# A change to a kernel

A Trainium2 kernel in raw Bass. Each change is traced through the code before it is run; then its result is given, and at the end why.

## The inputs

The reference program's inputs, by name, type and shape:

~~~text
x: float32 [4, 256, 128]
ctx_1024: float32 [4, 1601, 128]
mask_Bx1xSxS2_ff0: float32 [4, 1, 256, 1601]
L0_xattn_Wq: float32 [128, 128]
L0_xattn_bq: float32 [128]
L0_xattn_Wk: float32 [128, 128]
L0_xattn_bk: float32 [128]
L0_xattn_Wv: float32 [128, 128]
L0_xattn_bv: float32 [128]
L0_xattn_Wo: float32 [128, 128]
L0_xattn_bo: float32 [128]
L0_ffn_Wp: float32 [128, 128]
L0_ffn_sim_matrix: float32 [8, 128]
L0_ffn_temperature: float32 []
L0_ffn_W1: float32 [8, 128, 512]
L0_ffn_b1: float32 [8, 512]
L0_ffn_W2: float32 [8, 512, 128]
L0_ffn_b2: float32 [8, 128]
~~~

## The kernel

This version passes the check below. Parts that the changes do not touch are left out, as marked.

~~~python
from contextlib import ExitStack
import concourse.bass as bass
from concourse import mybir
ALU = mybir.AluOpType
ACT = mybir.ActivationFunctionType
AX_X = mybir.AxisListType.X
F32 = mybir.dt.float32
BF16 = mybir.dt.bfloat16
U32 = mybir.dt.uint32
P = 128
LN_EPS = 1e-5
L2_EPS = 1e-12
MASK_SCALE = -1e9
SUM_FLOOR = 1e-36
SUM_LEAST, SUM_MOST = 1e-25, 1e30
PARTS = 3
TERMS = [(0, 0), (0, 1), (0, 2), (1, 0), (1, 1), (2, 0)]
UP_SLOTS = [14, 15, 15, 16, 17, 18, 19, 20]
GELU_SLOTS = [21, 47]
DVE_PARTS = (0,)
CHOOSE_SLOTS = [18, 19]
WEIGH_SLOT = 21
MIXED_SLOTS = [24, 25, 26, 28, 29, 30, 31, 32, 33, 34, 35, 36, 37, 38, 40, 41]
DOWN_SLOTS = [49, 50, 51, 52, 54, 55, 56, 57]
LAG = 2
def layer(nc, x, ctx_kv, mask, Wq, bq, Wk, bk, Wv, bv, Wo, bo, Wp, sim, temp, W1, b1, W2, b2, out):
    B, S, D = x.shape
    KV = ctx_kv.shape[1]
    E, _, F = W1.shape
    H = 16
    HD = D // H
    HG = 4
    PAIRS = H // 2
    PR = 2 * HD
    CROW = len(TERMS) * PR
    KROWS = CROW + PARTS
    NCH = -(-KV // P)
    KEYS = [min(P, KV - c * P) for c in range(NCH)]
    SLOTS = HG * NCH
    TT = S // P
    NT = B * TT
    FC = F // P
    EF = E * FC
    GW = D + E
    INV_SQRT_D = float(D) ** -0.5
    BANK = 512
    NK4 = -(-NCH // 4)
    NM2 = -(-NCH // 2)
    MB = 3
    before = [("bias", 0, 0)] + [("ctxT", 0, i) for i in range(NK4)] + [("kT", 0, i) for i in range(NK4)] + \
        [("xnT0", 0, i) for i in range(NT // 4)] + [("q", 0, i) for i in range(B * S // BANK)] + \
        [("shift", 0, 0)] + [("v", 0, i) for i in range(NK4)] + [("maskT", 0, i) for i in range(MB)]
    first_batch = [(i, "maskT", 0, MB + i) for i in range(NM2 - MB)] + \
        [(27, "simT", 0, 0), (29, "WpT", 0, 0), (32, "WpSim", 0, 0)]
    during = [(0, "maskT", 0, 5), (1, "v", 0, 2), (2, "maskT", 0, 6), (3, "v", 0, 3), (4, "oT", -1, 3), (5, "ctxT", 1, 0), (6, "onT", -1, 0),
              (7, "ctxT", 1, 1), (8, "wo", -1, 0), (9, "ctxT", 1, 2), (10, "ctxT", 1, 3),
              (12, "xnT", -1, 0), (14, "gate", -1, 0), (21, "kT", 1, 0), (22, "kT", 1, 1), (22, "kT", 1, 2), (23, "kT", 1, 3),
              (25, "combT", -1, 0), (18, "oT", 0, 0), (27, "b2", -1, 0), (29, "shift", 1, 0), (31, "oT", 0, 1),
              (42, "maskT", 1, 0), (43, "oT", 0, 2), (44, "maskT", 1, 1), (46, "maskT", 1, 2),
              (47, "v", 1, 0), (48, "maskT", 1, 3), (50, "maskT", 1, 4), (51, "v", 1, 1)]
    after = [("oT", B - 1, 3), ("verdict", 0, 0), ("onT", B - 1, 0), ("wo", B - 1, 0), ("xnT", B - 1, 0), ("gate", B - 1, 0),
             ("combT", B - 1, 0), ("b2", B - 1, 0)]
    SCALAR_KINDS = ("ctxT", "kT", "maskT", "onT")
    def by_act(step):
        return step[0] in SCALAR_KINDS and not (step[0] == "kT" and step[1] > 0)
    HALF = E // 2
    UPE = FC // 2
    slot_of = {}
    first_half = [("up", 0, e, i) for e in range(HALF) for i in range(UPE)]
    mixed = [("down", 0, 0, t) for t in range(TT)]
    for e in range(HALF):
        if e + 1 < HALF:
            mixed += [("down", 0, e + 1, t) for t in range(TT)]
        mixed += [("up", 1, e, i) for i in range(UPE)]
    last_half = [("down", 1, e, t) for e in range(HALF) for t in range(TT)]
    for units, slots in ((first_half, UP_SLOTS), (mixed, MIXED_SLOTS), (last_half, DOWN_SLOTS)):
        slot_of.update(zip(units, slots, strict=True))
    order = first_half + mixed + last_half
    place = {unit: n for n, unit in enumerate(order)}
    def units_in(b, slot):
        return [(b - 1 - late, unit) for late in (1, 0) if b - 1 - late >= 0
                for unit in order if slot_of[unit] == slot + late * SLOTS]
    reader = ["down" if u[0] == "down" else "pre_dve" if u[3] in DVE_PARTS else "pre_act" for u in order]
    read_with = [sum(r == reader[n] for r in reader[:n + 1]) for n in range(len(order))]
    per_batch = {r: reader.count(r) for r in ("down", "pre_dve", "pre_act")}
    def read_count(b, unit):
        return b * per_batch[reader[place[unit]]] + read_with[place[unit]]
    b2_slot = next(slot for slot, kind, _, _ in during if kind == "b2")
    downs_before_b2 = sum(u[0] == "down" and slot_of[u] < b2_slot for u in order)
    late_units = [u for u in order if slot_of[u] >= SLOTS]
    UNITS, DOWNS = len(order), per_batch["down"]
    with ExitStack() as ctx:
        def sb(name, shape, dt=F32):
            return ctx.enter_context(nc.sbuf_tensor(name, shape, dt))
        def psum(name, shape):
            return ctx.enter_context(nc.psum_tensor(name, shape, F32))
        xs = sb("xs", [P, NT, D])
        ctx_nat = sb("ctx_nat", [P, NCH, D])
        mask_nat = sb("mask_nat", [P, MB, TT, 2 * P])
        maskT = sb("maskT", [P, NCH, S])
        ctxT = sb("ctxT", [P, KV])
        kT = sb("kT", [P, KV])
        kpart = [sb(f"kpart{i}", [P, KV], BF16) for i in range(PARTS)]
        kstack_flat = sb("kstack", [KROWS, PAIRS * KV], BF16)
        kstack = kstack_flat[:, :].rearrange("r (p k) -> r p k", p=PAIRS)
        qstack = sb("qstack", [KROWS, B, PAIRS, 2, S], BF16)
        vals = sb("vals", [P, NCH, H, HD + 1])
        masked = sb("masked", [P, 2, 4 * S])
        probs = sb("probs", [P, 2, 4 * S])
        w1 = sb("w1", [P, E, F])
        w2 = sb("w2", [P, EF, D])
        wq, wk, wv, wp = (sb(n, [P, D]) for n in ("wq", "wk", "wv", "wp"))
        wo = sb("wo", [P, D])
        bv_all, bo_all = sb("bv_all", [P, D]), sb("bo_all", [P, D])
        bias_rows = sb("bias_rows", [EF + 2, D])
        bias_cols = sb("bias_cols", [P, EF + 2])
        b2_rows = sb("b2_rows", [E, D])
        sim_rows = sb("sim_rows", [E, D])
        simT = sb("simT", [P, E])
        tiny = sb("tiny", [P, 16])
        wg = sb("wg", [P, GW])
        ident = sb("ident", [P, P])
        blk = sb("blk", [P, H])
# ... lines 124 to 133 left out
        ub = sb("ub", [P, S])
        shift = sb("shift", [H, S])
        shift_part = [sb(f"shift_part{i}", [H, S], BF16) for i in range(PARTS)]
        osum = sb("osum", [P, S])
        onat = sb("onat", [P, TT, H, HD])
        onT = sb("onT", [P, S])
        xn2 = sb("xn2", [P, TT, D])
        xn2T = sb("xn2T", [P, S])
# ... lines 142 to 154 left out
        hot = sb("hot", [P, E])
        combT = sb("combT", [E, S])
        inverses = sb("inverses", [P, B * HG, TT, 4])
        fine = sb("fine", [P, 2])
        verdict = sb("verdict", [1, 4], mybir.dt.int32)
        top_score = sb("top_score", [P, 2, 8])
        top_rows = sb("top_rows", [P, 4 * S])
        hid = sb("hid", [P, HALF * FC, S])
        flat = hid[:, :, :].rearrange("p a s -> p (a s)")
        xn1 = flat[:, 0:NT * D]
# ... lines 165 to 176 left out
        def bank_of(n):
            return free[n % len(free)] if n < len(before) else misc
        def used_before(n):
            if n < len(before):
                return n - len(free) if n >= len(free) else None
            return n - 1
        def attempt(ctx, exact):
            steps = list(before)
            at_slot = {(b, slot): [] for b in range(B) for slot in range(SLOTS)}
            for b in range(B):
                own = {(kind, b + rel, part) for _, kind, rel, part in first_batch} if b == 0 else set()
                planned = (first_batch if b == 0 else []) + [s for s in during if (s[1], b + s[2], s[3]) not in own]
                if exact:
                    planned = [(0 if s[1] == "maskT" and s[2] == 0 else s[0],) + s[1:] for s in planned]
                for slot, kind, rel, part in sorted(planned):
                    if 0 <= b + rel < B and (kind, b + rel, part) not in before:
                        at_slot[b, slot].append((len(steps), kind, b + rel, part))
                        steps.append((kind, b + rel, part))
            first_after = len(steps)
            steps += after
            number = {s: n for n, s in enumerate(steps)}
            by_scalar = [sum(map(by_act, steps[:n + 1])) for n in range(len(steps))]
            by_vector = [n + 1 - by_scalar[n] for n in range(len(steps))]
            def sem(name):
                return ctx.enter_context(nc.semaphore(name + ("_exact" if exact else "")))
# ... lines 202 to 249 left out
            def wait_for_pre(engine, b, unit):
                engine.wait_ge(ffn_full, b * UNITS + place[unit] + 1)
                _, h, e, _ = unit
                if h == 1:
                    engine.wait_ge(ffn_full, b * UNITS + place["down", 0, e, TT - 1] + 1)
                elif b > 0:
                    engine.wait_ge(ffn_full, (b - 1) * UNITS + place["down", 1, e, TT - 1] + 1)
            def rows(a, rep):
                return bass.AP(a.tensor, a.offset, [[0, rep]] + [list(d) for d in a.ap])
            @block.sync
            def _(sp):
                def load_ctx(b):
                    full = (NCH - 1) * P
                    if b > 0:
                        sp.wait_ge(misc_full, number["ctxT", b - 1, NK4 - 1] + 1)
                    sp.dma_start(ctx_nat[:, 0:NCH - 1, :],
                                 ctx_kv[b, 0:full, :].rearrange("(c p) d -> p c d", p=P)).then_inc(ctx_in, 16)
                    sp.dma_start(ctx_nat[0:KEYS[-1], NCH - 1, :], ctx_kv[b, full:KV, :]).then_inc(ctx_in, 16)
                def load_mask(b, i0, i1):
                    for i in range(i0, i1):
                        n = b * NM2 + i
                        if n >= MB:
                            sp.wait_ge(misc_full, number["maskT", (n - MB) // NM2, (n - MB) % NM2] + 1)
                        k0, k1 = 2 * i * P, min(2 * (i + 1) * P, KV)
                        sp.dma_start(mask_nat[:, n % MB, :, 0:k1 - k0],
                                     mask[b, 0].rearrange("(t p) k -> p t k", p=P)[:, :, k0:k1]).then_inc(mask_in[n % MB], 16)
                def stack_keys(b, hg):
                    sp.wait_ge(ksplit_done, b + 1)
                    if b > 0:
                        sp.wait_ge(scored, (b - 1) * SLOTS + (hg + 1) * NCH)
                    for pair in (2 * hg, 2 * hg + 1):
                        for t, (kp, _) in enumerate(TERMS):
                            sp.dma_start(kstack[t * PR:(t + 1) * PR, pair, :],
                                         kpart[kp][pair * PR:(pair + 1) * PR, :]).then_inc(ks_in[hg], 16)
                def place_shift(b):
                    sp.wait_ge(shift_ready, b + 1)
                    for i in range(PARTS):
                        sp.dma_start(qstack[CROW + i:CROW + i + 1, b].rearrange("o p a s -> o (p a) s"),
                                     shift_part[i][:, :]).then_inc(shift_in, 16)
# ... lines 289 to 301 left out
                for b in range(B):
                    if b == 0:
                        sp.dma_start(w1[:, :, :], W1.rearrange("e d f -> d e f")).then_inc(w1_in, 16)
                        for hg in range(HG):
                            sp.wait_ge(qs_in[hg], 16 * 2 * len(TERMS))
                        sp.dma_start(w2[:, :, :], W2.rearrange("e (c p) d -> p (e c) d", p=P)).then_inc(w2_in, 16)
                    if b + 1 < B:
# ... lines 309 to 325 left out
            def _(pool):
                chain = [0]
                def link(ins):
                    chain[0] += 1
                    ins.then_inc(pool_step, 1)
                    pool.wait_ge(pool_step, chain[0])
# ... lines 332 to 347 left out
                def split_keys(b):
                    pool.wait_ge(dve_took, by_vector[number["kT", b, NK4 - 1]])
                    if b > 0:
                        pool.wait_ge(ks_in[HG - 1], 16 * 2 * len(TERMS) * b)
                    link(nc.gpsimd.tensor_copy(kpart[0][:, :], kT[:, :]))
                    pool.wait_ge(kstat_done, b + 1)
                    link(nc.gpsimd.tensor_tensor(kT[:, :], kT[:, :], kpart[0][:, :], ALU.subtract))
                    link(nc.gpsimd.tensor_copy(kpart[1][:, :], kT[:, :]))
                    nc.gpsimd.tensor_tensor(kpart[2][:, :], kT[:, :], kpart[1][:, :],
                                            ALU.subtract).then_inc(ksplit_done, 1)
# ... lines 358 to 378 left out
            def _(pe):
                def misc_step(n, kind, b, i):
# ... lines 381 to 407 left out
                    elif kind == "kT":
                        pe.wait_ge(act_took, by_scalar[number["ctxT", b, NK4 - 1]])
                        k0, k1 = i * BANK, min((i + 1) * BANK, KV)
                        last = nc.tensor.matmul(misc[:, 0:k1 - k0], wk[:, :], ctxT[:, k0:k1], start=True, stop=True)
                    elif kind == "v":
                        if b == 0:
                            pe.wait_ge(w_in, 16 * 8)
                        pe.wait_ge(act_took, by_scalar[number["ctxT", b, NK4 - 1]])
                        for j, c in enumerate(range(4 * i, min(4 * i + 4, NCH))):
                            k = KEYS[c]
# ... lines 418 to 446 left out
                    elif kind == "onT":
                        pe.wait_ge(dve_took, by_vector[number["oT", b, HG - 1]])
                        for t in range(TT):
                            last = nc.tensor.transpose(misc[:, t * P:(t + 1) * P],
                                                       onat[:, t].rearrange("p h d -> p (h d)"), ident[:, :])
                    elif kind == "wo":
                        pe.wait_ge(act_took, by_scalar[number["onT", b, 0]])
                        for t in range(TT):
                            last = nc.tensor.matmul(misc[:, t * D:(t + 1) * D], onT[:, t * P:(t + 1) * P], wo[:, :],
                                                    start=True, stop=True)
                    elif kind == "xnT":
                        pe.wait_ge(xn2_ready, b + 1)
                        for t in range(TT):
                            last = nc.tensor.transpose(misc[:, t * P:(t + 1) * P], xn2[:, t, :], ident[:, :])
                    elif kind == "gate":
                        pe.wait_ge(dve_took, by_vector[number["xnT", b, 0]])
                        for t in range(TT):
                            last = nc.tensor.matmul(misc[:, t * GW:(t + 1) * GW], xn2T[:, t * P:(t + 1) * P], wg[:, :],
                                                    start=True, stop=True)
                    elif kind == "combT":
                        pe.wait_ge(comb_ready, b + 1)
                        for t in range(TT):
                            last = nc.tensor.transpose(misc[0:E, t * P:(t + 1) * P], comb[:, t, :], ident[:, :])
                    elif kind == "b2":
                        pe.wait_ge(dve_took, by_vector[number["combT", b, 0]])
                        for t in range(TT):
                            last = nc.tensor.matmul(misc[:, t * D:(t + 1) * D], combT[:, t * P:(t + 1) * P],
                                                    b2_rows[:, :], start=True, stop=True)
                    last.then_inc(misc_full, 1)
                def stacked(b, hg):
                    pe.wait_ge(ks_in[hg], 16 * 2 * len(TERMS) * (b + 1))
                    if b == 0:
                        pe.wait_ge(qs_in[hg], 16 * 2 * len(TERMS))
                    if hg == 0:
                        pe.wait_ge(shift_in, 16 * PARTS * (b + 1))
                def products(b, hg, ch, to):
                    k = KEYS[ch]
                    for j in range(2):
                        pair = 2 * hg + j
                        last = nc.tensor.matmul(to[0:k, j * BANK:(j + 1) * BANK],
                                                kstack[:, pair, ch * P:ch * P + k],
                                                qstack[:, b, pair].rearrange("r a s -> r (a s)"),
                                                start=True, stop=True)
                    return last
                def scores(b, hg, ch):
                    g = b * SLOTS + hg * NCH + ch
                    if ch == 0:
                        stacked(b, hg)
                    if g >= 2:
                        pe.wait_ge(masked_done, g - 1)
                    if exact and ch == 0:
                        pe.wait_ge(top_taken, b * HG + hg + 1)
                    products(b, hg, ch, score[g % 2]).then_inc(scored, 1)
# ... lines 500 to 519 left out
                def values(g):
                    b, hg, ch = g // SLOTS, g % SLOTS // NCH, g % NCH
                    if ch == 0 and g > 0:
                        pe.wait_ge(pv_taken, g // NCH)
                    pe.wait_ge(exp_done, g + 1)
                    k = KEYS[ch]
                    for j in range(4):
                        last = nc.tensor.matmul(pv[32 * j:32 * j + HD + 1, 0:S], vals[0:k, ch, 4 * hg + j, :],
                                                probs[0:k, g % 2, j * S:(j + 1) * S], start=(ch == 0),
                                                stop=(ch == NCH - 1), tile_position=(0, 32 * j))
                    last.then_inc(pv_done, 1)
                def ffn_unit(b, unit):
                    kind, h, e, part = unit
                    n = b * UNITS + place[unit]
                    if n >= 2:
                        was = order[(n - 2) % UNITS]
                        pe.wait_ge(read_out[reader[place[was]]], read_count((n - 2) // UNITS, was))
                    bank = ffn[n % 2]
                    if kind == "up":
                        if n == 0:
                            pe.wait_ge(w1_in, 16)
                        for j in range(2):
                            c = 2 * part + j
                            last = nc.tensor.matmul(bank[:, j * S:(j + 1) * S],
                                                    w1[:, h * HALF + e, c * P:(c + 1) * P], xn2T[:, :],
                                                    start=True, stop=True)
                    else:
                        if part == 0:
                            pe.wait_ge(gelu_done, (2 * b + h) * HALF + e + 1)
                        if b == 0 and h == 0 and e == 0:
                            pe.wait_ge(w2_in, 16)
                        for c in range(FC):
                            last = nc.tensor.matmul(bank[:, 0:D], hid[:, e * FC + c, part * P:(part + 1) * P],
                                                    w2[:, (h * HALF + e) * FC + c, :], start=(c == 0),
                                                    stop=(c == FC - 1))
                    last.then_inc(ffn_full, 1)
                for n, (kind, b, i) in enumerate(before):
                    misc_step(n, kind, b, i)
                    pe.wait_ge(zeroed, 1)
                pe.wait_ge(act_took, by_scalar[len(before) - 1])
                pe.wait_ge(dve_took, by_vector[len(before) - 1])
                for b in range(B):
                    for slot in range(SLOTS):
                        g = b * SLOTS + slot
                        for step in at_slot[b, slot]:
                            misc_step(*step)
                        if exact and slot % NCH == 0:
                            largest(b, slot // NCH)
                        scores(b, slot // NCH, slot % NCH)
                        if g >= LAG:
                            values(g - LAG)
                        for fb, unit in units_in(b, slot):
                            ffn_unit(fb, unit)
                for g in range(B * SLOTS - LAG, B * SLOTS):
                    values(g)
                for unit in late_units:
                    ffn_unit(B - 2, unit)
                for n in range(first_after, len(steps)):
                    misc_step(n, *steps[n])
                    if steps[n][0] == "gate":
                        for unit in first_half:
                            ffn_unit(B - 1, unit)
                for unit in mixed + last_half:
                    ffn_unit(B - 1, unit)
            @block.scalar
            def _(act):
                def misc_step(n, kind, b, i):
                    misc = bank_of(n)
                    if by_act((kind, b, i)):
                        act.wait_ge(misc_full, n + 1)
                    if kind == "ctxT":
                        if b > 0 and i == 0:
                            act.wait_ge(misc_full, number["v", b - 1, NK4 - 1] + 1)
                        k0, k1 = i * BANK, min((i + 1) * BANK, KV)
                        nc.scalar.activation(ctxT[:, k0:k1], misc[:, 0:k1 - k0], ACT.Copy).then_inc(act_took, 1)
                    elif kind == "kT" and b == 0:
                        if i == 0:
                            act.wait_ge(dve_took, 1)
                        k0, k1 = i * BANK, min((i + 1) * BANK, KV)
                        nc.scalar.activation(kT[:, k0:k1], misc[:, 0:k1 - k0], ACT.Identity,
                                             bias=bias_cols[:, EF + 1:EF + 2]).then_inc(act_took, 1)
                    elif kind == "maskT":
                        c0, c1 = 2 * i, min(2 * i + 2, NCH)
                        if b > 0:
                            act.wait_ge(masked_done, b * SLOTS - NCH + c1)
                        k = KEYS[c1 - 1]
                        nc.scalar.activation(maskT[0:k, c0:c1, :].rearrange("p c s -> p (c s)"),
                                             misc[0:k, 0:(c1 - c0) * S], ACT.Copy, scale=MASK_SCALE).then_inc(act_took, 1)
                    elif kind == "onT":
                        nc.scalar.activation(onT[:, :], misc[:, 0:S], ACT.Copy).then_inc(act_took, 1)
                    elif kind == "gate":
                        act.wait_ge(misc_full, n + 1)
                        for t in range(TT):
                            nc.scalar.activation(junk[:, :], misc[:, t * GW:t * GW + D], ACT.Square,
                                                 accum_out=sumsq[:, t:t + 1]).then_inc(sq_done, 1)
                            act.wait_ge(sq_done, b * TT + t + 1)
                def weigh(b):
                    act.wait_ge(diff_ready, b + 1)
                    nc.scalar.activation(ediff[:, :], diff[:, :], ACT.Exp).then_inc(ediff_ready, 1)
                def exps(g):
                    k = KEYS[g % NCH]
                    act.wait_ge(masked_done, g + 1)
                    if g >= 2:
                        act.wait_ge(pv_done, g - 1)
                    nc.scalar.activation(probs[0:k, g % 2, :], masked[0:k, g % 2, :], ACT.Exp).then_inc(exp_done, 1)
                def hidden(b, unit):
                    _, h, e, part = unit
                    wait_for_pre(act, b, unit)
                    for j in range(2):
                        c = e * FC + 2 * part + j
                        k = h * HALF * FC + c
                        last = nc.scalar.activation(hid[:, c, :],
                                                    ffn[(b * UNITS + place[unit]) % 2][:, j * S:(j + 1) * S],
                                                    ACT.Identity, bias=bias_cols[:, k:k + 1])
                    last.then_inc(pre_act, 1)
                def gelu(b, h, e):
                    for part in range(UPE):
                        unit = ("up", h, e, part)
                        act.wait_ge(read_out[reader[place[unit]]], read_count(b, unit))
                    layer_e = hid[:, e * FC:(e + 1) * FC, :].rearrange("p c s -> p (c s)")
                    nc.scalar.activation(layer_e, layer_e, ACT.Gelu).then_inc(gelu_done, 1)
                act.dma_start(xs[:, :, :], x.rearrange("b (t p) d -> p (b t) d", p=P)).then_inc(x_in, 16)
                act.dma_start(wq[:, :], Wq).then_inc(q_in, 16)
                for dst, src in ((wv[:, :], Wv), (bv_all[:, :], rows(bv, P)), (bo_all[:, :], rows(bo, P)),
                                 (b2_rows[:, :], b2), (sim_rows[:, :], sim), (wp[:, :], Wp), (wo[:, :], Wo),
                                 (tiny[:, 0:1], bass.AP(temp.tensor, temp.offset, [[0, P], [1, 1]]))):
                    act.dma_start(dst, src).then_inc(w_in, 16)
                for n, (kind, b, i) in enumerate(before):
                    misc_step(n, kind, b, i)
                    if kind == "kT" and i == NK4 - 1:
                        act.wait_ge(act_took, by_scalar[n])
                        nc.scalar.activation(kpart[0][:, :], kT[:, :], ACT.Copy).then_inc(kcopy_done, 1)
                    if kind == "q" and i == B * S // BANK - 1:
                        act.wait_ge(qsplit_done, 1)
                        for part in range(PARTS):
                            for a in range(2):
                                nc.scalar.activation(qhalf[part][:, :, a, :],
                                                     qpart[part].rearrange("p (b s) -> p b s", b=B), ACT.Copy,
                                                     scale=half[:, a:a + 1]).then_inc(qhalf_ready, 1)
                    if kind == "shift":
                        act.wait_ge(krest_done, 1)
                        nc.scalar.activation(kpart[1][:, :], kT[:, :], ACT.Copy).then_inc(kcopy_done, 1)
                for b in range(B):
                    for slot in range(SLOTS):
                        for step in at_slot[b, slot]:
                            misc_step(*step)
                        if b * SLOTS + slot > 0:
                            exps(b * SLOTS + slot - 1)
                        if b > 0 and slot == WEIGH_SLOT:
                            weigh(b - 1)
                        for fb, unit in units_in(b, slot):
                            if reader[place[unit]] == "pre_act":
                                hidden(fb, unit)
                        if b > 0 and slot in GELU_SLOTS:
                            for e in range(HALF):
                                gelu(b - 1, GELU_SLOTS.index(slot), e)
                exps(B * SLOTS - 1)
                for n in range(first_after, len(steps)):
                    misc_step(n, *steps[n])
                weigh(B - 1)
                for h, units in enumerate((first_half, mixed)):
                    for unit in units:
                        if reader[place[unit]] == "pre_act":
                            hidden(B - 1, unit)
                            gelu(B - 1, unit[1], unit[2])
            @block.vector
            def _(dve):
                chain = [0]
                def link(ins):
                    chain[0] += 1
                    ins.then_inc(dve_step, 1)
                    dve.wait_ge(dve_step, chain[0])
                def moments_of(tile, n):
                    link(nc.vector.bn_stats(stats[:, n, :], tile))
                    link(nc.vector.bn_aggr(moments[:, n, :], stats[:, n, :]))
                def split_keys_first():
                    dve.wait_ge(kcopy_done, 1)
                    dve.wait_ge(kstat_done, 1)
                    nc.vector.tensor_tensor(kT[:, :], kT[:, :], kpart[0][:, :], ALU.subtract).then_inc(krest_done, 1)
                    bound(0)
                    dve.wait_ge(kcopy_done, 2)
                    nc.vector.tensor_tensor(kpart[2][:, :], kT[:, :], kpart[1][:, :],
                                            ALU.subtract).then_inc(ksplit_done, 1)
                def key_extremes(b):
                    last_step = number["kT", b, NK4 - 1]
                    if b == 0:
                        dve.wait_ge(act_took, by_scalar[last_step])
                    else:
                        dve.wait_ge(dve_took, by_vector[last_step])
                    nc.vector.tensor_reduce(kmax[:, :], kT[:, :], AX_X, ALU.max,
                                            apply_absolute_value=True).then_inc(kstat_done, 1)
                def bound(b):
                    dve.wait_ge(kstat_done, b + 1)
                    link(nc.vector.tensor_scalar(ub[:, :], qs[:, b * S:(b + 1) * S], kmax[:, :], None, ALU.mult))
                    nc.vector.scalar_tensor_tensor(out=ub[:, :], in0=ub[:, :], scalar=-1.0, in1=ub[:, :],
                                                   op0=ALU.mult, op1=ALU.max).then_inc(ub_ready, 1)
                def misc_step(n, kind, b, i):
# ... lines 717 to 719 left out
                    dve.wait_ge(misc_full, n + 1)
                    if kind == "verdict":
                        nc.vector.tensor_reduce(fine[0:1, 1:2], misc[0:1, 0:P], AX_X, ALU.min).then_inc(dve_took, 1)
                        dve.wait_ge(dve_took, by_vector[n])
                        link(nc.vector.tensor_scalar(verdict[:, 0:1], fine[0:1, 1:2], 0.5, None, ALU.is_lt))
                    elif kind == "bias":
                        nc.vector.tensor_copy(bias_cols[:, :], misc[:, 0:EF + 2]).then_inc(dve_took, 1)
# ... lines 727 to 740 left out
                    elif kind == "v":
                        c0, c1 = 4 * i, min(4 * i + 4, NCH)
                        k = KEYS[c1 - 1]
                        w = c1 - c0
                        bvv = bv_all[0:k, :].rearrange("p (h d) -> p h d", d=HD)
                        bvv = bass.AP(bvv.tensor, bvv.offset, [list(bvv.ap[0]), [0, w]] + [list(d) for d in bvv.ap[1:]])
                        nc.vector.tensor_tensor(vals[0:k, c0:c1, :, 0:HD],
                                                misc[0:k, 0:w * D].rearrange("p (c h d) -> p c h d", c=w, d=HD),
                                                bvv, ALU.add).then_inc(dve_took, 1)
                    elif kind == "shift":
                        if b > 0:
                            dve.wait_ge(shift_in, 16 * PARTS * b)
                        if exact:
                            nc.vector.memset(shift[:, :], 0.0).then_inc(dve_took, 1)
                        else:
                            nc.vector.tensor_copy(shift[:, :], misc[0:H, 0:S]).then_inc(dve_took, 1)
                        dve.wait_ge(dve_took, by_vector[n])
                        link(nc.vector.tensor_copy(shift_part[0][:, :], shift[:, :]))
                        link(nc.vector.tensor_tensor(shift[:, :], shift[:, :], shift_part[0][:, :], ALU.subtract))
                        link(nc.vector.tensor_copy(shift_part[1][:, :], shift[:, :]))
                        nc.vector.tensor_tensor(shift_part[2][:, :], shift[:, :], shift_part[1][:, :],
                                                ALU.subtract).then_inc(shift_ready, 1)
                    elif kind == "kT":
                        if i == 0:
                            dve.wait_ge(ksplit_done, b)
                        k0, k1 = i * BANK, min((i + 1) * BANK, KV)
                        nc.vector.tensor_scalar(kT[:, k0:k1], misc[:, 0:k1 - k0], bias_cols[:, EF + 1:EF + 2], None,
                                                ALU.add).then_inc(dve_took, 1)
                    elif kind == "simT":
# ... lines 770 to 772 left out
                    elif kind == "WpSim":
                        nc.vector.tensor_copy(wg[:, D:GW], misc[:, 0:E]).then_inc(dve_took, 1)
                    elif kind == "oT":
                        o = misc[:, 0:S].rearrange("p (t r) -> p t r", r=32)
                        inv = inverses[:, b * HG + i]
                        flat_inv = inv.rearrange("p t j -> p (t j)")
                        link(nc.vector.tensor_scalar(flat_inv, o[:, :, HD], SUM_FLOOR, None, ALU.max))
                        link(nc.vector.reciprocal(flat_inv, flat_inv))
                        if i == 0 and b > 0:
                            dve.wait_ge(misc_full, number["onT", b - 1, 0] + 1)
                        r = bass.AP(inv.tensor, inv.offset, [list(d) for d in inv.ap] + [[0, HD]])
                        nc.vector.tensor_tensor(onat[:, :, 4 * i:4 * i + 4, :],
                                                misc[:, 0:S].rearrange("p (t j r) -> p t j r", t=TT, r=32)[:, :, :, 0:HD],
                                                r, ALU.mult).then_inc(dve_took, 1)
                    elif kind == "wo":
                        at = slice(b * TT, (b + 1) * TT)
                        nc.vector.tensor_tensor(xs[:, at, :], xs[:, at, :],
# ... lines 790 to 803 left out
                    elif kind == "combT":
                        nc.vector.tensor_copy(combT[:, :], misc[0:E, 0:S]).then_inc(dve_took, 1)
                    elif kind == "b2":
                        at = slice(b * TT, (b + 1) * TT)
# ... lines 808 to 813 left out
                def normalise(b):
                    dve.wait_ge(rstd_ready, b + 2)
                    for t in range(TT):
                        last = nc.vector.tensor_scalar(xn2[:, t, :], xs[:, b * TT + t, :], moments[:, t, 0:1],
                                                       rstd[:, t:t + 1], ALU.subtract, ALU.mult)
                        if t < TT - 1:
                            link(last)
                    last.then_inc(xn2_ready, 1)
                def choose(b, t):
                    if t == 0:
                        dve.wait_ge(rnorm_ready, b + 1)
                    link(nc.vector.tensor_scalar(gsc[:, t, :], graw[:, t, :], rnorm[:, t:t + 1], tiny[:, 1:2],
                                                 ALU.mult, ALU.mult))
                    link(nc.vector.max(top[:, t, :], gsc[:, t, :]))
                    link(nc.vector.max_index(topi[:, t, :], top[:, t, :], gsc[:, t, :]))
                    if t == TT - 1:
                        link(nc.vector.tensor_copy(topf[:, :, :], topi[:, :, :]))
                        nc.vector.tensor_tensor(diff[:, :], top[:, :, 1], top[:, :, 0],
                                                ALU.subtract).then_inc(diff_ready, 1)
                def combine(b):
                    dve.wait_ge(ediff_ready, b + 1)
                    link(nc.vector.tensor_scalar(den[:, :], ediff[:, :], 1.0, None, ALU.add))
                    link(nc.vector.reciprocal(p1[:, :], den[:, :]))
                    link(nc.vector.tensor_tensor(p2[:, :], ediff[:, :], p1[:, :], ALU.mult))
                    for t in range(TT):
                        link(nc.vector.tensor_scalar(hot[:, :], iota8[:, :], topf[:, t, 0:1], p1[:, t:t + 1],
                                                     ALU.is_equal, ALU.mult))
                        link(nc.vector.tensor_scalar(comb[:, t, :], iota8[:, :], topf[:, t, 1:2], p2[:, t:t + 1],
                                                     ALU.is_equal, ALU.mult))
                        link(nc.vector.tensor_tensor(comb[:, t, :], comb[:, t, :], hot[:, :], ALU.add))
                    dve.sem_inc(comb_ready, 1)
                def norm_sim():
                    link(nc.vector.reciprocal(tiny[:, 1:2], tiny[:, 0:1]))
                    link(nc.vector.tensor_tensor(junk[0:E, :], sim_rows[:, :], sim_rows[:, :], ALU.mult))
                    link(nc.vector.tensor_reduce(tiny[0:E, 4:5], junk[0:E, :], AX_X, ALU.add))
                    nc.vector.tensor_scalar(tiny[0:E, 2:3], tiny[0:E, 4:5], L2_EPS ** 2, None,
                                            ALU.max).then_inc(sq_pool, 1)
                    bov = bass.AP(bo_all[:, :].tensor, bo_all[:, :].offset,
                                  [list(bo_all[:, :].ap[0]), [0, NT], [1, D]])
                    dve.wait_ge(xn1_ready, NT)
                    link(nc.vector.tensor_tensor(xs[:, :, :], xs[:, :, :], bov, ALU.add))
                def scale_sim():
                    dve.wait_ge(rsim_ready, 1)
                    nc.vector.tensor_scalar(sim_rows[:, :], sim_rows[:, :], tiny[0:E, 3:4], None,
                                            ALU.mult).then_inc(sn_ready, 1)
                def masked_scores(scores, half_, ch):
                    k = KEYS[ch]
                    m = maskT[0:k, ch, :]
                    m4 = bass.AP(m.tensor, m.offset, [list(m.ap[0]), [0, 4], list(m.ap[1])])
                    return nc.vector.tensor_tensor(masked[0:k, half_, :].rearrange("p (h s) -> p h s", h=4),
                                                   scores[0:k, :].rearrange("p (h s) -> p h s", h=4), m4, ALU.add)
                def judge():
                    flat_inv = inverses[:, :, :, :].rearrange("p g t j -> p (g t j)")
                    link(nc.vector.tensor_scalar(top_rows[:, 0:B * HG * TT * 4], flat_inv, 1.0 / SUM_LEAST, None, ALU.is_lt))
                    link(nc.vector.tensor_scalar(flat_inv, flat_inv, 1.0 / SUM_MOST, None, ALU.is_gt))
                    link(nc.vector.tensor_tensor(flat_inv, flat_inv, top_rows[:, 0:B * HG * TT * 4], ALU.min))
                    nc.vector.tensor_reduce(fine[:, 0:1], flat_inv, AX_X, ALU.min).then_inc(fine_ready, 1)
                def add_mask(g):
                    b, ch = g // SLOTS, g % NCH
                    k = KEYS[ch]
                    dve.wait_ge(scored, g + 1)
                    if g % SLOTS < NCH:
                        dve.wait_ge(act_took, by_scalar[number["maskT", b, ch // 2]])
                    if g >= 2:
                        dve.wait_ge(exp_done, g - 1)
# ... lines 879 to 884 left out
                def largest(b, hg):
                    hgn = b * HG + hg
                    if hg == 0:
                        dve.wait_ge(act_took, by_scalar[number["maskT", b, NM2 - 1]])
                    if hgn > 0:
                        dve.wait_ge(exp_done, hgn * NCH)
                    for ch in range(NCH):
# ... lines 892 to 896 left out
                        turned = score[1][:, :].rearrange("p (j k) -> p j k", k=P)[:, :, 0:k]
                        link(nc.vector.tensor_reduce(top_score[:, min(ch, 1), :], turned, AX_X, ALU.max))
                        if ch > 0:
                            link(nc.vector.tensor_tensor(top_score[:, 0, :], top_score[:, 0, :], top_score[:, 1, :],
# ... lines 901 to 909 left out
                def take_values(hgn):
                    dve.wait_ge(pv_done, (hgn + 1) * NCH)
                    if hgn > 0:
                        dve.wait_ge(misc_full, number["oT", (hgn - 1) // HG, (hgn - 1) % HG] + 1)
                    nc.vector.tensor_copy(osum[:, :], pv[:, 0:S]).then_inc(pv_taken, 1)
                def hidden(b, unit):
                    _, h, e, part = unit
                    wait_for_pre(dve, b, unit)
                    k = (h * HALF + e) * FC + 2 * part
                    bias = bias_cols[:, k:k + 2]
                    bias = bass.AP(bias.tensor, bias.offset, [list(d) for d in bias.ap] + [[0, S]])
                    nc.vector.tensor_tensor(hid[:, e * FC + 2 * part:e * FC + 2 * part + 2, :],
                                            ffn[(b * UNITS + place[unit]) % 2][:, :].rearrange(
                                                "p (c s) -> p c s", c=2), bias, ALU.add).then_inc(pre_dve, 1)
                def take_down(b, unit):
# ... lines 925 to 928 left out
                    if b == B - 1 or taken >= b * DOWNS + downs_before_b2:
                        dve.wait_ge(dve_took, by_vector[number["b2", b, 0]])
                    if taken > 0:
                        dve.wait_ge(down_taken, taken)
                    n2 = b * TT + t
                    g_e = h * HALF + e
                    nc.vector.scalar_tensor_tensor(out=xs[:, n2, :], in0=ffn[n % 2][:, 0:D],
                                                   scalar=comb[:, t, g_e:g_e + 1], in1=xs[:, n2, :],
                                                   op0=ALU.mult, op1=ALU.add).then_inc(down_taken, 1)
                def take_unit(b, unit):
                    if reader[place[unit]] == "down":
                        take_down(b, unit)
                    elif reader[place[unit]] == "pre_dve":
                        hidden(b, unit)
                    if unit == order[-1]:
                        dve.wait_ge(down_taken, (b + 1) * DOWNS)
                        dve.sem_inc(result_ready, 1)
# ... lines 946 to 956 left out
                nc.vector.tensor_scalar(var_eps[:, :], moments[:, :, 1], LN_EPS, None, ALU.add).then_inc(ve_ready, 1)
                misc_step(0, *steps[0])
                dve.wait_ge(consts, 3)
                link(nc.vector.tensor_scalar(negblk[:, :], blk[:, :], -1.0, None, ALU.mult))
# ... lines 961 to 964 left out
                for n in range(NT):
                    nc.vector.tensor_scalar(xn1[:, n * D:(n + 1) * D], xs[:, n, :], moments[:, n, 0:1],
                                            rstd[:, n:n + 1], ALU.subtract, ALU.mult).then_inc(xn1_ready, 1)
                for n, (kind, b, i) in enumerate(before):
                    if kind == "shift":
                        key_extremes(0)
                        split_keys_first()
                    if kind == "v" and i == 0:
                        dve.wait_ge(w_in, 16 * 8)
                    if n > 0:
                        misc_step(n, kind, b, i)
                dve.wait_ge(consts, 4)
                for b in range(B):
                    for slot in range(SLOTS):
                        g = b * SLOTS + slot
                        if slot % NCH == LAG and g > LAG:
                            take_values(g // NCH - 1)
                        for step in at_slot[b, slot]:
                            misc_step(*step)
                        if exact and slot % NCH == 0:
                            largest(b, slot // NCH)
                        add_mask(g)
                        if b == 0 and slot == 12:
                            norm_sim()
                        if b == 0 and slot == 25:
                            scale_sim()
                        if b + 1 < B and slot == 24:
                            key_extremes(b + 1)
                            bound(b + 1)
                        if b > 0:
                            if slot == 10:
                                normalise(b - 1)
                            if slot in CHOOSE_SLOTS:
                                choose(b - 1, CHOOSE_SLOTS.index(slot))
                            if slot == WEIGH_SLOT:
                                combine(b - 1)
                        for fb, unit in units_in(b, slot):
                            take_unit(fb, unit)
                take_values(B * HG - 1)
                for unit in late_units:
                    take_unit(B - 2, unit)
                for n in range(first_after, len(steps)):
                    if steps[n][0] == "verdict":
                        judge()
                    if steps[n][0] == "xnT":
                        normalise(B - 1)
                    if steps[n][0] == "combT":
                        for t in range(TT):
                            choose(B - 1, t)
                        for unit in first_half:
                            if reader[place[unit]] == "pre_dve":
                                hidden(B - 1, unit)
                        combine(B - 1)
                    misc_step(n, *steps[n])
                for unit in mixed + last_half:
                    take_unit(B - 1, unit)
        with ExitStack() as own:
            attempt(own, False)
        redo = nc.values_load(verdict[0:1, 0:1], min_val=0, max_val=1)
        with nc.If(redo != 0):
            with ExitStack() as own:
                attempt(own, True)
_INS = ["x", "ctx_1024", "mask_Bx1xSxS2_ff0", "L0_xattn_Wq", "L0_xattn_bq", "L0_xattn_Wk", "L0_xattn_bk",
        "L0_xattn_Wv", "L0_xattn_bv", "L0_xattn_Wo", "L0_xattn_bo", "L0_ffn_Wp", "L0_ffn_sim_matrix",
        "L0_ffn_temperature", "L0_ffn_W1", "L0_ffn_b1", "L0_ffn_W2", "L0_ffn_b2"]
def kernel(**inputs):
    import numpy as _np
    import concourse.bacc as _bacc
    from concourse import mybir as _mybir
    from concourse.bass_utils import run_bass_kernel_spmd as _run
    nc = _bacc.Bacc("TRN2", target_bir_lowering=False, num_devices=1)
    arrays, args = {}, []
    for name in _INS:
        a = _np.ascontiguousarray(inputs[name])
        if a.ndim == 0:
            a = a.reshape(1)
        arrays[f"in_{name}_dram"] = a
        args.append(nc.dram_tensor(f"in_{name}_dram", a.shape, _mybir.dt.from_np(a.dtype), kind="ExternalInput").ap())
    shape = inputs["x"].shape
    args.append(nc.dram_tensor("out_0_dram", shape, _mybir.dt.float32, kind="ExternalOutput").ap())
    layer(nc, *args)
    r = _run(nc, [arrays], core_ids=[0])
    return r.results[0]["out_0_dram"]
~~~

## The check

Each version is built for the chip and then run in the instruction-level simulator with its race detector on. The run must end, and the outputs must be finite and agree with the reference within bounds. A version can fail by a data race, a semaphore race, a deadlock, NaN or inf, wrong values, a read of memory that it has not written, or a refusal by the build. The simulator fills memory that was never written with NaN and refuses most reads of bytes that still belong to an earlier tile.

## Change 1, to the kernel above

~~~diff
--- before.py
+++ after.py
@@ -16,12 +16,13 @@
 PARTS = 3
 TERMS = [(0, 0), (0, 1), (0, 2), (1, 0), (1, 1), (2, 0)]
 UP_SLOTS = [14, 15, 15, 16, 17, 18, 19, 20]
-GELU_SLOTS = [21, 47]
+GELU_SLOTS = [21, 54]
+LATE_STEPS = ["oT", "verdict", "onT", "wo", "wo", "xnT", "xnT", "gate"]
 DVE_PARTS = (0,)
 CHOOSE_SLOTS = [18, 19]
 WEIGH_SLOT = 21
-MIXED_SLOTS = [24, 25, 26, 28, 29, 30, 31, 32, 33, 34, 35, 36, 37, 38, 40, 41]
-DOWN_SLOTS = [49, 50, 51, 52, 54, 55, 56, 57]
+MIXED_SLOTS = [24, 26, 28, 30, 32, 33, 34, 35, 36, 38, 39, 40, 41, 43, 45, 47]
+DOWN_SLOTS = [56, 57, 58, 59, 60, 61, 62, 63]
 LAG = 2
 def layer(nc, x, ctx_kv, mask, Wq, bq, Wk, bk, Wv, bv, Wo, bo, Wp, sim, temp, W1, b1, W2, b2, out):
     B, S, D = x.shape
@@ -52,12 +53,12 @@
         [("shift", 0, 0)] + [("v", 0, i) for i in range(NK4)] + [("maskT", 0, i) for i in range(MB)]
     first_batch = [(i, "maskT", 0, MB + i) for i in range(NM2 - MB)] + \
         [(27, "simT", 0, 0), (29, "WpT", 0, 0), (32, "WpSim", 0, 0)]
-    during = [(0, "maskT", 0, 5), (1, "v", 0, 2), (2, "maskT", 0, 6), (3, "v", 0, 3), (4, "oT", -1, 3), (5, "ctxT", 1, 0), (6, "onT", -1, 0),
-              (7, "ctxT", 1, 1), (8, "wo", -1, 0), (9, "ctxT", 1, 2), (10, "ctxT", 1, 3),
-              (12, "xnT", -1, 0), (14, "gate", -1, 0), (21, "kT", 1, 0), (22, "kT", 1, 1), (22, "kT", 1, 2), (23, "kT", 1, 3),
-              (25, "combT", -1, 0), (18, "oT", 0, 0), (27, "b2", -1, 0), (29, "shift", 1, 0), (31, "oT", 0, 1),
-              (42, "maskT", 1, 0), (43, "oT", 0, 2), (44, "maskT", 1, 1), (46, "maskT", 1, 2),
-              (47, "v", 1, 0), (48, "maskT", 1, 3), (50, "maskT", 1, 4), (51, "v", 1, 1)]
+    during = [(0, "maskT", 0, 5), (2, "maskT", 0, 6), (3, "v", 0, 1), (3, "v", 0, 2), (3, "v", 0, 3), (4, "oT", -1, 3),
+              (5, "ctxT", 1, 0), (6, "onT", -1, 0), (7, "ctxT", 1, 1), (8, "wo", -1, 0), (9, "ctxT", 1, 2),
+              (10, "ctxT", 1, 3), (12, "xnT", -1, 0), (14, "gate", -1, 0), (18, "oT", 0, 0), (20, "kT", 1, 0),
+              (22, "kT", 1, 1), (22, "kT", 1, 2), (22, "kT", 1, 3), (25, "combT", -1, 0), (27, "b2", -1, 0),
+              (29, "shift", 1, 0), (31, "oT", 0, 1), (42, "maskT", 1, 0), (43, "oT", 0, 2), (44, "maskT", 1, 1),
+              (46, "maskT", 1, 2), (48, "maskT", 1, 3), (49, "v", 1, 0), (50, "maskT", 1, 4)]
     after = [("oT", B - 1, 3), ("verdict", 0, 0), ("onT", B - 1, 0), ("wo", B - 1, 0), ("xnT", B - 1, 0), ("gate", B - 1, 0),
              ("combT", B - 1, 0), ("b2", B - 1, 0)]
     SCALAR_KINDS = ("ctxT", "kT", "maskT", "onT")
@@ -87,7 +88,9 @@
         return b * per_batch[reader[place[unit]]] + read_with[place[unit]]
     b2_slot = next(slot for slot, kind, _, _ in during if kind == "b2")
     downs_before_b2 = sum(u[0] == "down" and slot_of[u] < b2_slot for u in order)
-    late_units = [u for u in order if slot_of[u] >= SLOTS]
+    late_at = {}
+    for n, unit in enumerate(u for u in order if slot_of[u] >= SLOTS):
+        late_at.setdefault(LATE_STEPS[min(n, len(LATE_STEPS) - 1)], []).append(unit)
     UNITS, DOWNS = len(order), per_batch["down"]
     with ExitStack() as ctx:
         def sb(name, shape, dt=F32):
@@ -572,10 +575,10 @@
                             ffn_unit(fb, unit)
                 for g in range(B * SLOTS - LAG, B * SLOTS):
                     values(g)
-                for unit in late_units:
-                    ffn_unit(B - 2, unit)
                 for n in range(first_after, len(steps)):
                     misc_step(n, *steps[n])
+                    for unit in late_at.get(steps[n][0], []):
+                        ffn_unit(B - 2, unit)
                     if steps[n][0] == "gate":
                         for unit in first_half:
                             ffn_unit(B - 1, unit)
@@ -670,10 +673,15 @@
                         for fb, unit in units_in(b, slot):
                             if reader[place[unit]] == "pre_act":
                                 hidden(fb, unit)
-                        if b > 0 and slot in GELU_SLOTS:
-                            for e in range(HALF):
-                                gelu(b - 1, GELU_SLOTS.index(slot), e)
+                        for h, gelu_slot in enumerate(GELU_SLOTS):
+                            fb = b - 1 - gelu_slot // SLOTS
+                            if slot == gelu_slot % SLOTS and fb >= 0:
+                                for e in range(HALF):
+                                    gelu(fb, h, e)
                 exps(B * SLOTS - 1)
+                if GELU_SLOTS[1] >= SLOTS:
+                    for e in range(HALF):
+                        gelu(B - 2, 1, e)
                 for n in range(first_after, len(steps)):
                     misc_step(n, *steps[n])
                 weigh(B - 1)
@@ -996,13 +1004,11 @@
                                 normalise(b - 1)
                             if slot in CHOOSE_SLOTS:
                                 choose(b - 1, CHOOSE_SLOTS.index(slot))
-                            if slot == WEIGH_SLOT:
+                            if slot == WEIGH_SLOT + 1:
                                 combine(b - 1)
                         for fb, unit in units_in(b, slot):
                             take_unit(fb, unit)
                 take_values(B * HG - 1)
-                for unit in late_units:
-                    take_unit(B - 2, unit)
                 for n in range(first_after, len(steps)):
                     if steps[n][0] == "verdict":
                         judge()
@@ -1016,6 +1022,8 @@
                                 hidden(B - 1, unit)
                         combine(B - 1)
                     misc_step(n, *steps[n])
+                    for unit in late_at.get(steps[n][0], []):
+                        take_unit(B - 2, unit)
                 for unit in mixed + last_half:
                     take_unit(B - 1, unit)
         with ExitStack() as own:
~~~

### Trace

1. The diff in order.
   - Constants: `GELU_SLOTS` second entry 47 becomes 54. `LATE_STEPS` is new. `MIXED_SLOTS` spreads over 24..47. `DOWN_SLOTS` becomes 56..63.
   - `during`: `v` part 1 moves from slot 51 (next batch) to slot 3 (own batch), `v` 2 from 1 to 3, `v` 0 from 47 to 49; `kT` moves to 20, 22, 22, 22. It touches the `misc` bank, `vals`, `kT`.
   - `late_units` becomes the dictionary `late_at`.
   - PE tail: late downs of batch B-2 are interleaved with the `after` steps.
   - ACT: second-half `gelu` at slot 54 % SLOTS, plus a tail call.
   - DVE: `combine` moves to slot 22; late `take_unit` calls are interleaved in the tail.

2. Sizes. `during` names `maskT` parts 0..6 and ends at slot 51, and `NK4` is 4, so NCH = 13 and SLOTS = 52 fit. UP_SLOTS has 8 entries and HALF*UPE must match: HALF = 4, UPE = 2, FC = 4, TT = 2. Then `mixed` has 2 + 3*2 + 4*2 = 16 units and `last_half` 8. The new lists hold 16 and 8, so `strict=True` is satisfied. UNITS = 32, DOWNS = 16.

3. Is every `v` step still present once per batch? For b = 0 all four are in `before` and are skipped. For b >= 1, part 0 comes at slot 49 of b-1, and parts 1, 2, 3 at slot 3 of b, sorted in that order. So `number["v", b, 3]` exists and remains the last `v`. The ACT wait `number["v", b - 1, NK4 - 1]` before overwriting `ctxT` at slot 5 therefore covers parts 1 and 2.

4. Can `vals` be overwritten early or read late? Part 1 holds chunks 4..7. Their last readers in batch b-1 are slots 43..46, issued by `values(g - LAG)` at slots 45..48. Chunk 11 is read at slot 52, that is slot 0 of b, and chunk 12 at slot 1. The `v` matmuls come at slot 3 on PE; DVE waits `misc_full, n + 1`, and the Trainium skill's TensorE page says MATMULs start and complete in program order. The overwrite is late enough. Part 0 at slot 49 follows `values(42)` at slot 44. For the reads, chunk 4 of b is used by `values` at slot 6 behind `exp_done`, which follows `masked_done` of slot 4; DVE issues that `add_mask` after the three `v` writes of slot 3, and the ScalarE/VectorE queues are strict FIFO by the Trainium skill's PSUM page. The increment itself is in left-out lines of `add_mask`.

5. `kT` at 20, 22, 22, 22. Could the three steps in one slot lock PE and DVE? PE's reuse of `misc` waits for the previous reader through `used_before` (`n - 1`); DVE performs the matching `misc_step` before `add_mask(22)`. `add_mask(21)` needs `scored` 22, issued at PE slot 21. Nothing circles. `dve.wait_ge(ksplit_done, b)` still guards the first write, and `key_extremes(b + 1)` at slot 24 follows all four.

6. Mixed units by hand: d0t0 24, d0t1 26, d1t0 28, d1t1 30, u0p0 32, u0p1 33, d2t0 34, ..., u3p0 45, u3p1 47. The slots rise, so issue order equals `place`, and the bank `n % 2` alternates across batches since UNITS is even. `downs_before_b2` counts downs below slot 27: 24 and 26, giving 2 (previously 3). The next down is at 28, after b2's `misc_step` at 27, so `dve.wait_ge(dve_took, by_vector[...b2...])` names an earlier DVE step. The wait inside the b2 step, if any, is in left-out lines; the variable is recomputed.

7. Is gelu for h = 1 before its downs? On ACT `54 // 52 = 1`, so `fb = b - 2` at slot `54 % 52 = 2`; first trip b = 2, fb = 0. The downs of fb = b-2 come at slots 4..11 through `late = 1`: 56 - 52 = 4 and 63 - 52 = 11. `gelu` waits the counts of both readers, whose last ups were at slots 45 and 47. The order of gelu completions is (fb, h=1), then (b-1, h=0) at slot 21, matching `(2 * b + h) * HALF + e + 1`. Batch B-2 gets its tail call after `exps(B * SLOTS - 1)`; none is lost or repeated.

8. Does the longer life of the second half collide with anything? `hid`: first ups of b-1 come at slot 14, and `wait_for_pre` demands `place["down", 1, e, TT - 1] + 1` of the earlier batch, now reached by slot 11. `xn2T`: rewritten at slot 12 of b, with the last up of b-2 at slot 47 of b-1. `comb`: the downs of b-2 read it at slots 4..11, and `combine(b - 1)` rewrites it at slot 22 on the same FIFO engine, past many linked waits. These regions are disjoint in time.

9. `combine` at 22 while ACT's `weigh` stays at 21. `combine` waits `ediff_ready, b + 1`; `weigh` needs `diff_ready` from slot 19. `combT` on PE waits `comb_ready` at slot 25, and the first down reader is slot 24, after it. In the tail `combine(B - 1)` is reached only after all late downs.

10. Tail distribution: units 0..7 go to oT, verdict, onT, wo, wo, xnT, xnT, gate. All these kinds occur once in `after`. PE runs step then unit; DVE runs step then `take_unit` in the same order. Unit 0 waits the reader of up(1,3,0), unit 2 waits unit 0 (taken after oT), unit 7 waits unit 5 (taken after xnT). Could verdict deadlock? DVE takes unit 0, then `judge`, then verdict; PE issued unit 0 before verdict, so both advance. For gate, PE issues it after unit 6, whose wait is unit 4, taken after wo. First-half unit 1 needs unit 7's reader, taken after DVE's gate step, which precedes the first-half readers. No cycle shows.

11. `result_ready` now rises at slot 11 rather than 5 for b-2. Who waits on it is in left-out lines. A waiter that must also serve slots 6..11, such as the producer of `rstd_ready` needed by `normalise(b - 1)` at slot 10, would stall; this is not shown and is the residual risk.

12. Forecast: the printed lines give every moved access a wait. The riskiest is the late down's reading of `hid` against the next batch's first ups, closed by `engine.wait_ge(ffn_full, (b - 1) * UNITS + place["down", 1, e, TT - 1] + 1)`. The version is expected to pass; a hang through the unseen waiter of step 11 ranks second.

Verdict before the run: it passes the check (chance of passing: 85 in 100).

### Result

The version passed the check.

## Why change 1 passed

A near version deadlocked:

~~~text
DeadlockException: Deadlock detected!
simulate(): machine quiescent with 44 timeline(s) still parked — deadlock:
  core 0 I-3129: parked on SemWait { wait: SyncWait { sync_type: semaphore, id: 153, ant_name: Some("gelu_done"), wait_mode: sem_ge_imm, wait_value: Some(21), wait_reg: None }, receive_overhead_ns: 29 }
  core 0 I-367: parked on SemWait { wait: SyncWait { sync_type: semaphore, id: 155, ant_name: Some("result_ready"), wait_mode: sem_ge_imm, wait_value: Some(3), wait_reg: None }, receive_overhead_ns: 0 }
[cut]
~~~

From that version to this one (the hunks that bear on the fault; 4 others are left out):

~~~diff
--- before.py
+++ after.py
@@ -573,8 +576,8 @@
                 for g in range(B * SLOTS - LAG, B * SLOTS):
                     values(g)
-                for unit in late_units:
-                    ffn_unit(B - 2, unit)
                 for n in range(first_after, len(steps)):
                     misc_step(n, *steps[n])
+                    for unit in late_at.get(steps[n][0], []):
+                        ffn_unit(B - 2, unit)
                     if steps[n][0] == "gate":
                         for unit in first_half:
@@ -677,10 +680,10 @@
                                     gelu(fb, h, e)
                 exps(B * SLOTS - 1)
+                if GELU_SLOTS[1] >= SLOTS:
+                    for e in range(HALF):
+                        gelu(B - 2, 1, e)
                 for n in range(first_after, len(steps)):
                     misc_step(n, *steps[n])
                 weigh(B - 1)
-                if GELU_SLOTS[1] >= SLOTS:
-                    for e in range(HALF):
-                        gelu(B - 2, 1, e)
                 for h, units in enumerate((first_half, mixed)):
                     for unit in units:
~~~

The easiest place to break is the start of the batch tail, where PE needs `gelu_done` for the late downs of batch B-2. The passing version calls `gelu(B - 2, 1, e)` directly after `exps(B * SLOTS - 1)` and before ACT's loop over the `after` steps. Its inputs are the h = 1 ups, the last in slot 47 of the main loop, so that call needs no `after` step.

In the near version the call stood after that loop and after `weigh(B - 1)`. The message shows a wait for `gelu_done` at 21. By `(2 * b + h) * HALF + e + 1` with HALF = 4, that is b = 2, h = 1, e = 0: the first late down. The five earlier groups of four leave the count at 20. PE issued these downs before its `after` steps, so it likely parked there. ACT's loop waits `misc_full` for `onT`, which PE had not issued, and never reached the gelu. The parked wait for `result_ready` at 3 fits batch 2 being unfinished, since DVE raises it after the batch's last down.

Spreading the downs alone would not be enough (not run): unit 0 follows `oT`, still before PE's `onT`. The code and the message fit this rule: an engine parked on a wait does not reach the instructions that follow it in its program.

On a chip. No chip run of this version is shown, and a pass in the simulator leaves that open.

The trace in hindsight. The forecast was right, but the deciding cause was only partly reached. Step 7 noted "its tail call after `exps(B * SLOTS - 1)`" and checked that no gelu was lost. It did not ask what happens if ACT meets `onT` first. Step 10 tested PE against DVE and left out PE's `gelu_done` wait and ACT's part in the tail.

Step 2 is false in "ends at slot 51": the new `during` ends at slot 50; 51 was the old list. Its NCH = 13 still fits.

The other printed counts hold on recount, among them 2 downs before b2, unit 0 waiting on up(1,3,0), and downs at slots 4 to 11. The pass settles step 11's doubt about `result_ready` in the simulator. Steps 4, 6 and 11 touched left-out lines and said so.

To carry over. When work is carried past a batch boundary into a tail, check on every engine that its producer is issued before any wait on a step that the consumer's engine issues only after that work.
